# A change to a kernel

A Trainium2 kernel in raw Bass for eight cores. Each change is traced through the code before it is run; then its result is given, and at the end why.

## The inputs

The reference program's inputs, by name, type and shape, before any split over the cores:

~~~text
L0_attn_hidden_states: float32 [1, 2048, 128]
L0_attn_Wq: float32 [128, 128]
L0_attn_bq: float32 [128]
L0_attn_Wk: float32 [128, 128]
L0_attn_bk: float32 [128]
L0_attn_Wv: float32 [128, 128]
L0_attn_bv: float32 [128]
L0_attn_Wo: float32 [128, 128]
L0_attn_bo: float32 [128]
L0_attn_rel_W: float32 [3, 256]
L0_attn_rel_b: float32 [3]
L0_attn_logical_bias: float32 [16, 3]
L0_attn_gate_W: float32 [16, 128]
L0_attn_gate_b: float32 [16]
L0_ffn_Wr1: float32 [128, 64]
L0_ffn_br1: float32 [64]
L0_ffn_ln_scale: float32 [64]
L0_ffn_ln_bias: float32 [64]
L0_ffn_Wr2: float32 [64, 8]
L0_ffn_br2: float32 [8]
L0_ffn_W1: float32 [8, 128, 1024]
L0_ffn_b1: float32 [8, 1024]
L0_ffn_W2: float32 [8, 512, 128]
L0_ffn_b2: float32 [8, 128]
~~~

## The kernel

This version passes the check below. Parts that the changes do not touch are left out, as marked.

~~~python
from contextlib import ExitStack
from dataclasses import dataclass
import concourse.bass as bass
from concourse import mybir
F32 = mybir.dt.float32
F16 = mybir.dt.float16
I32 = mybir.dt.int32
ALU = mybir.AluOpType
ACT = mybir.ActivationFunctionType
AX_X = mybir.AxisListType.X
P = 128
NCORES = 8
S, D = 2048, 128
H, HD = 16, 8
# ... lines 15 to 17 left out
NS = 512
FC = S // NS
CT = NS // P
GROUPS, SIDES, GH = 4, 2, 2
SIDE = P // SIDES
PIECE = GH * HD
LOW_QUERIES, SHIFT_ROW, LOW_KEYS = PIECE, 2 * PIECE, 3 * PIECE
SHIFT_ROWS = 2 * GH
SHIFT_UNIT = 32.0
UQ = P // GH
UNITS = OWN // UQ
# ... lines 29 to 35 left out
HALVES = 2
# ... lines 37 to 39 left out
VG, VH = 4, 2
VP = H // VH
VW = VH * HD + 1
# ... lines 43 to 50 left out
FIRST = [("ident", P), ("wkC", D), ("bkC", 1), ("wqS", GROUPS * P),
         ("bqS", GROUPS), ("qmask", 1), ("zmask", GH), ("relI", 3), ("relJ", 3), ("gateT", 2 * H), ("relb", 3),
         ("gateb", H), ("gateb2", HPS), ("bias", 3 * BH)]
LATER = [("wvT", D), ("woT", GH * D), ("bv", VP * HD), ("bo", D), ("diag", IB), ("wr1", R1), ("br1", R1), ("lns", R1), ("lnb", R1),
         ("wr2", E), ("br2", E), ("b2", D), ("before", E * E), ("b1", E * 2 * FT)]
AT, n = {}, 0
for _name, _w in FIRST + LATER:
    AT[_name] = slice(n, n + _w)
# ... lines 59 to 62 left out
def build(nc, x, consts, w1, w2, out):
# ... lines 64 to 66 left out
    with ctx:
        def sb(name, shape, dt, c=ctx):
            return c.enter_context(nc.sbuf_tensor(name, shape, dt))
        def sem(name, c=ctx):
            return c.enter_context(nc.semaphore(name))
        psS = ctx.enter_context(nc.psum_tensor("psS", [P, 2, 2 * NS], F32))
        psO = ctx.enter_context(nc.psum_tensor("psO", [P, NS], F32))
        psM = ctx.enter_context(nc.psum_tensor("psM", [P, 2, NS], F32))
        psX = ctx.enter_context(nc.psum_tensor("psX", [P, NS], F32))
        banks = [psS[:, 0, 0:NS], psS[:, 0, NS:], psS[:, 1, 0:NS], psS[:, 1, NS:],
                 psO[:, :], psM[:, 0, :], psM[:, 1, :], psX[:, :]]
# ... lines 78 to 108 left out
def variance_and_bits(nc, dve, done, eps, g, t):
    variance_with_eps(nc, done, eps, g, slice(t, t + 1))
# ... lines 111 to 137 left out
def layer(nc, sb, sem, g):
    C, xs, banks, cst = g["C"], g["xs"], g["banks"], g["cst"]
    psS, psO, psM, psX = g["psS"], g["psO"], g["psM"], g["psX"]
    stats, mv, rstd, offset = g["stats"], g["mv"], g["rstd"], g["offset"]
    p_dram, a_dram, w1, w2, out = g["p_dram"], g["a_dram"], g["w1"], g["w2"], g["out"]
    with ExitStack() as ctx:
# ... lines 144 to 147 left out
        V = sb("V", [P, T, H // VH, VW], F32, ctx)
# ... lines 149 to 151 left out
        zm = sb("zm", [P, GH], F16, ctx)
        qum = sb("qum", [P, GROUPS, OWN], F16, ctx)
        qud = sb("qud", [P, GROUPS, OWN], F16, ctx)
        qb = sb("qb", [P, UNITS, GROUPS, GH, UQ], F16, ctx)
# ... lines 156 to 182 left out
        osb = sb("osb", [P, VH * P], F32, ctx)
        den = sb("den", [P, VH, VG], F32, ctx)
        att = sb("att", [P, VP, HD], F32, ctx)
        attT = sb("attT", [VP * HD, GH, P], F32, ctx)
# ... lines 187 to 209 left out
        names = ["first", "later", "bn", "rs", "xn", "xn_act", "tr", "xt", "kc", "kh", "kl", "units", "w_small", "w_q",
# ... lines 211 to 213 left out
                 "exps", "av", "osb", "o_ps", "den", "att", "attb", "aT_ps", "aT", "y_ps", "bo", "y", "st",
# ... lines 215 to 220 left out
        for half in range(HALVES):
            s[f"k_in{half}"] = sem(f"a_k_in{half}", ctx)
            for w in range(P // UQ):
                for v in range(SIDES):
                    s[f"st_in{half}{w}{v}"] = sem(f"a_st_in{half}{w}{v}", ctx)
                    if half:
                        s[f"st_late{half}{w}{v}"] = sem(f"a_st_late{half}{w}{v}", ctx)
        for w in range(P // UQ):
# ... lines 229 to 233 left out
        UB = UQ // IB // SIDES
        ST_INS = 16 * 2
        W2_PIECES = 4
        QSCALE = float(HD) ** -0.5
# ... lines 238 to 249 left out
        def cols(c):
            return slice(c * NS, (c + 1) * NS)
        def unit(n):
            return divmod(n, P // UQ)
        def relation_sums(t, c):
            half, at = divmod(c, FC // HALVES)
            return prob[:, t, half, :, at * NS:(at + 1) * NS]
# ... lines 257 to 260 left out
        WHOLE = slice(0, CW)
        QUARTERS = (slice(0, NS), slice(NS, CW))
        def place(t, c, cols=None):
            return 2 * (0 if (t, c) == (0, 0) else 3 + c if t == 1 else 1 + QUARTERS.index(cols))
        max_banks = (psM[:, 0, :], psM[:, 1, :], psX[:, :])
# ... lines 266 to 269 left out
        with nc.Block() as block:
            @block.sync
            def _(sp):
# ... lines 273 to 276 left out
                def stack_keys(half):
                    sp.wait_ge(s["kl"], 2 * (half + 1))
                    here = slice(half * CW, (half + 1) * CW)
                    for first, part in ((0, kh), (LOW_QUERIES, kh), (LOW_KEYS, kl)):
                        for v in range(SIDES):
                            sp.dma_start(kst[v * SIDE + first:v * SIDE + first + PIECE, :, here],
                                         part[v * SIDE:(v + 1) * SIDE, here]).then_inc(s[f"k_in{half}"], 16)
# ... lines 284 to 287 left out
                def write_parts(t, c, w, cols=WHOLE):
                    k, mine = half_of(t, c), slice(w * UQ, (w + 1) * UQ)
                    sp.dma_start(p_dram[k, mine, :, cols], pp[mine, k % 2, :, cols]).then_inc(s[f"p_out{w}"], 16)
                def read_stack(t, c, w, written, cols=WHOLE, landed="st_in"):
                    k, mine = half_of(t, c), slice(w * UQ, (w + 1) * UQ)
                    whole = p_dram[k, mine, :, cols].rearrange("(b v i) a n -> v (i a) b n", v=SIDES, i=IB)
                    high = p_dram[k, mine, 0:4:2, cols].rearrange("(b v i) r n -> v (i r) b n", v=SIDES, i=IB)
                    blocks = slice(w * UB, (w + 1) * UB)
# ... lines 296 to 320 left out
                def load_w1(e):
# ... lines 322 to 330 left out
                    for half in range(2):
                        here = slice(half * F, (half + 1) * F)
                        sp.dma_start(w1raw[e % 2][:, here], w1[e, :, here]).then_inc(s[f"w1_in{e % 2}{half}"], 16)
                    sp.wait_ge(s[f"w1_in{e % 2}0"], 16 * (e // 2 + 1))
                def load_w2(i):
# ... lines 336 to 339 left out
                    some = slice(i * E // W2_PIECES, (i + 1) * E // W2_PIECES)
# ... lines 341 to 346 left out
                for half in range(HALVES):
                    sp.wait_ge(s[f"k_in{half}"], K_INS)
# ... lines 349 to 397 left out
            def _(pool):
# ... lines 399 to 404 left out
                nc.gpsimd.tensor_tensor(wnat[:, 0:2], C("relI")[:, 0:2], C("relI")[:, 2:3].to_broadcast([P, 2]),
                                        ALU.subtract).then_inc(s["w_nat"], 1)
                nc.gpsimd.tensor_copy(wnat[:, 2:], C("gateT")).then_inc(s["w_nat"], 1)
                nc.gpsimd.tensor_tensor(drb[:, :], C("relb")[:, 0:2], C("relb")[:, 2:3].to_broadcast([P, 2]),
                                        ALU.subtract).then_inc(s["w_nat"], 1)
                J = C("relJ")
                nc.gpsimd.tensor_tensor(dJ[:, 0:2], J[:, 0:2], J[:, 2:3].to_broadcast([P, 2]), ALU.subtract).then_inc(s["w_small"], 1)
                nc.gpsimd.tensor_tensor(dJ[:, 2:3], J[:, 1:2], J[:, 0:1], ALU.subtract).then_inc(s["w_small"], 1)
                L = C("bias").rearrange("p (r h) -> p r h", h=BH)
                nc.gpsimd.tensor_tensor(dL[:, 0:2, :], L[:, 0:2, :], L[:, 2:3, :].to_broadcast([P, 2, BH]),
# ... lines 415 to 425 left out
                nc.gpsimd.memset(V[:, :, :, VW - 1:VW], 1.0).then_inc(s["v_ones"], 1)
# ... lines 427 to 429 left out
                def diagonal(n):
                    t, w = unit(n)
                    blocks = slice(n * UB, (n + 1) * UB)
                    rows = slice(w * UB * H, (w + 1) * UB * H)
                    nc.gpsimd.tensor_tensor(
                        acur[:, t, rows, :],
                        ast[:, blocks, :].rearrange("p b (h a) -> p (b h) a", a=1).to_broadcast([P, UB * H, IB]),
                        diag[:, :].rearrange("p (a i) -> p a i", a=1).to_broadcast([P, UB * H, IB]),
# ... lines 438 to 457 left out
                def queries(n):
                    full = [P, GROUPS, GH, UQ]
                    mine = qud[:, :, n * UQ:(n + 1) * UQ]
                    nc.gpsimd.tensor_tensor(qb[:, n], mine.rearrange("p g (a i) -> p g a i", a=1).to_broadcast(full),
                                            zm[:, :].rearrange("p (a z b) -> p a z b", a=1, b=1).to_broadcast(full),
# ... lines 463 to 467 left out
                for r in range(2):
                    nc.gpsimd.tensor_tensor(gated[:, :, r, :], gate, dL[:, r:r + 1, 0:H].to_broadcast([P, QT, H]),
                                            ALU.mult).then_inc(s["gate"], 1)
                nc.gpsimd.tensor_tensor(gtop[:, :, :], gate2, dL[:, 2:3, H:].to_broadcast([P, UNITS, HPS]),
                                        ALU.mult).then_inc(s["gate"], 1)
                pool.wait_ge(s["gate"], 3)
                for t in range(QT):
                    twice = gated[:, t, :, :].rearrange("p r (a h) -> p r a h", a=1).to_broadcast([P, 2, 2, H])
                    nc.gpsimd.tensor_copy(gparts[:, 0, t], twice).then_inc(s["gparts"], 1)
                for t in range(QT):
                    twice = gated[:, t, :, :].rearrange("p r (a h) -> p r a h", a=1).to_broadcast([P, 2, 2, H])
# ... lines 479 to 500 left out
                nc.gpsimd.tensor_tensor(xs[:, 0:QT, :], xs[:, 0:QT, :],
                                        C("bo").rearrange("p (a d) -> p a d", a=1).to_broadcast([P, QT, D]),
# ... lines 503 to 506 left out
                def split_w1(e):
                    raw = w1raw[e % 2]
                    for half in range(2):
                        pool.wait_ge(s[f"w1_in{e % 2}{half}"], 16 * (e // 2 + 1))
# ... lines 511 to 527 left out
            def _(act):
                act.dma_start(cst[:, 0:N_FIRST], g["consts"][:, 0:N_FIRST]).then_inc(s["first"], 16)
                act.preload_act_table_set("natural_log_exp_and_others")
                def root(c):
                    rough_root(nc, act, s["rs"], g, slice(CT * c, CT * (c + 1)), ROOT_STEPS * c)
                def normalize(c):
                    act.wait_ge(s["rs"], ROOT_STEPS * (c + 1))
                    for t in range(CT * c + ON_DVE, CT * (c + 1)):
                        nc.scalar.activation(xn[:, t, :], xs[:, t, :], ACT.Identity, bias=offset[:, t:t + 1],
                                             scale=rstd[:, t:t + 1]).then_inc(s["xn_act"], 1)
# ... lines 538 to 574 left out
                def values(c):
                    act.wait_ge(s["v_ps"], c + 1)
                    nc.scalar.copy(V[:, CT * c:CT * (c + 1), :, 0:VW - 1],
                                   banks[VALUES[c % 2]].rearrange("p (t g n) -> p t g n", t=CT, g=H // VH)).then_inc(s["v"], 1)
                root(0)
                normalize(0)
                root(1)
                tokens(0)
                normalize(1)
# ... lines 584 to 586 left out
                normalize(2)
                root(3)
                normalize(3)
# ... lines 590 to 611 left out
                def top_columns(n):
# ... lines 613 to 615 left out
                    for z in range(GH):
                        half = slice(z * UQ, (z + 1) * UQ)
                        nc.scalar.activation(
                            shpad[half, :, :].rearrange("p g (v r) -> p g v r", v=SIDES)[:, :, :, SHIFT_ROW + GH + z],
                            gtop[half, n, :].rearrange("p (g v) -> p g v", v=SIDES), ACT.Copy,
                            scale=-1.0).then_inc(s["sh_top"], 1)
                def shift_rows(n):
# ... lines 623 to 625 left out
                    nc.scalar.activation(qb[row:row + SHIFT_ROWS, n].rearrange("p g z i -> p (g z i)"),
                                         psX[row:row + SHIFT_ROWS, :], ACT.Copy,
# ... lines 628 to 638 left out
                def copy_outputs(n):
# ... lines 640 to 642 left out
                    nc.scalar.copy(osb[:, :], psO[:, 0:VH * P]).then_inc(s["osb"], 1)
                def copy_transposed(n):
# ... lines 645 to 648 left out
                    nc.scalar.copy(attT[:, :, w * UQ:(w + 1) * UQ],
                                   psX[0:VP * HD, 2 * P:3 * P].rearrange("p (z i) -> p z i", z=GH)).then_inc(s["aT"], 1)
                def copy_tokens(t):
# ... lines 652 to 655 left out
                def column_root(roots):
                    rough_root(nc, act, s[roots], g, slice(0, 1))
# ... lines 658 to 685 left out
                beside.update({ROUTE_AT["copy_tokens"]: (copy_tokens, 0), ROUTE_AT["router_gelu"]: (router_gelu, 0),
                               ROUTE_AT["copy_hidden"]: (copy_hidden, 0), ROUTE_AT["sigmoid"]: (sigmoid, 0),
                               ROUTE_AT["token_statistics"] + 1: (column_root, "rs0"),
                               ROUTE_AT["router_statistics"] + 1: (column_root, "hrs0")})
                for k in range(STEPS):
# ... lines 691 to 694 left out
                    if n > 0 and j == OUT_TRANSPOSE_AT - 1:
# ... lines 696 to 705 left out
                beside = {LAST_AT["copy_transposed"]: copy_transposed, LAST_AT["copy_tokens"]: copy_tokens,
# ... lines 707 to 713 left out
            def _(dve):
                def statistics(c):
# ... lines 716 to 725 left out
                    return slice(CT * c, CT * (c + 1))
                def normalize(c):
                    tiles = slice(CT * c, CT * (c + 1))
                    dve.wait_ge(s["rs"], ROOT_STEPS * c + 6)
                    nc.vector.scalar_tensor_tensor(offset[:, tiles], mv[:, tiles, 0], -1.0, rstd[:, tiles], ALU.mult,
                                                   ALU.mult).then_inc(s["rs"], 1)
                    for t in range(CT * c, CT * c + ON_DVE):
                        nc.vector.tensor_scalar(xn[:, t, :], xs[:, t, :], mv[:, t, 0:1], rstd[:, t:t + 1],
                                                ALU.subtract, ALU.mult).then_inc(s["xn"], 1)
                def root(c):
                    newton_root(nc, dve, s["rs"], g, slice(CT * c, CT * (c + 1)), ROOT_STEPS * c)
# ... lines 737 to 742 left out
                for c in range(FC):
                    if c + 1 < FC:
                        tiles = statistics(c + 1)
                    if c == 3:
                        low_keys(0)
                    root(c)
                    normalize(c)
                    if c + 1 < FC:
                        variance_with_eps(nc, s["rs"], LN_EPS, g, tiles)
                low_keys(1)
                dve.wait_ge(s["w_small"], 4)
                nc.vector.scalar_tensor_tensor(dL[:, 2, :], dL[:, 0, :], 0.0, dL[:, 1, :], ALU.max, ALU.max).then_inc(s["w_top"], 1)
                dve.wait_ge(s["nat_ps"], 1)
                dve.wait_ge(s["w_nat"], 3)
                nat = banks[NATURAL][:, 0:QT * (2 + H)].rearrange("p (t n) -> p t n", t=QT)
                nc.vector.tensor_tensor(alpha[:, :, :], nat[:, :, 0:2],
                                        drb[:, :].rearrange("p (a n) -> p a n", a=1).to_broadcast([P, QT, 2]),
                                        ALU.add).then_inc(s["nat"], 1)
                nc.vector.tensor_tensor(gate, nat[:, :, 2:],
                                        C("gateb").rearrange("p (a n) -> p a n", a=1).to_broadcast([P, QT, H]),
                                        ALU.add).then_inc(s["nat"], 1)
                nat2 = banks[NATURAL][:, P:P + UNITS * HPS].rearrange("p (n h) -> p n h", n=UNITS)
                nc.vector.tensor_tensor(gate2, nat2,
                                        C("gateb2").rearrange("p (a n) -> p a n", a=1).to_broadcast([P, UNITS, HPS]),
                                        ALU.add).then_inc(s["nat"], 1)
                dve.wait_ge(s["nat"], 1)
                nc.vector.tensor_scalar(turn[:, :, 0:2], alpha[:, :, :], -1.0, None, ALU.mult).then_inc(s["turn"], 1)
                nc.vector.tensor_tensor(turn[:, :, 2], alpha[:, :, 1], alpha[:, :, 0], ALU.subtract).then_inc(s["turn"], 1)
                nc.vector.tensor_tensor(turn[:, :, 3], alpha[:, :, 0], alpha[:, :, 1], ALU.subtract).then_inc(s["turn"], 1)
                for gr in range(GROUPS):
                    dve.wait_ge(s["qum"], gr // 2 * 2 + 2)
                    nc.vector.scalar_tensor_tensor(qud[:, gr, :], banks[OWN_QUERIES[gr // 2]][:, gr % 2 * OWN:(gr % 2 + 1) * OWN],
                                                   bqs[:, gr:gr + 1], qum[:, gr, :], ALU.add,
                                                   ALU.subtract).then_inc(s["qud"], 1)
                def sums(c):
                    dve.wait_ge(s["ex"], EXPS * c + 4)
                    a = relation_sums(0, c)
                    nc.vector.tensor_tensor(a, a, ex[:, 0, c % 2, :, :], ALU.add).then_inc(s["add0"], 1)
                    dve.wait_ge(s["add0"], c + 1)
                    nc.vector.tensor_scalar(a, a, CAP, None, ALU.min).then_inc(s["sum0"], 1)
                def cap(c):
                    dve.wait_ge(s["add_last"], c - FC // HALVES + 1)
                    a = relation_sums(0, c)
                    nc.vector.tensor_scalar(a, a, CAP, None, ALU.min).then_inc(s["sum0"], 1)
                def maxima(lo, hi):
                    for m in range(lo, min(hi, MAXS)):
                        dve.wait_ge(s["mxs"], m + 1)
                        nc.vector.reduce_max(mx[:, m:m + 1], psM[:, m % 2, :], AX_X).then_inc(s["mxused"], 1)
                def maximum(job):
                    if job.first:
                        dve.wait_ge(s["sh"], GH * job.unit)
                    dve.wait_ge(s["mxs"], job.done)
                    nc.vector.reduce_max(mx[:, job.m:job.m + 1], max_banks[job.bank], AX_X).then_inc(s["mxused"], 1)
                def shift(n):
                    dve.wait_ge(s["mxused"], MAXS * (n + 1))
                    dve.wait_ge(s["zero_sh"], 1)
                    if n > 0:
                        dve.wait_ge(s["sh_ps"], n)
                    for z in range(GH):
                        half = slice(z * UQ, (z + 1) * UQ)
                        nc.vector.tensor_reduce(
                            shpad[half, :, :].rearrange("p g (v r) -> p g v r", v=SIDES)[:, :, :, SHIFT_ROW + z],
                            mx[half, :].rearrange("p (c g v) -> p g v c", c=FC, v=SIDES), AX_X, ALU.max,
                            negate=True).then_inc(s["sh"], 1)
                def shift_rows(n):
                    dve.wait_ge(s["sh_ps"], n + 1)
                    dve.wait_ge(s["qb"], n + 1)
# ... lines 810 to 831 stand in the diff
                    nc.vector.tensor_tensor(xs[:, t, :], xs[:, t, :], psX[:, 3 * P:], ALU.add).then_inc(s["y"], 1)
                    dve.wait_ge(s["y"], t + 1)
                    nc.vector.bn_stats(stats[:, t, :], xs[:, t, :]).then_inc(s["st"], 1)
                def token_statistics(t):
                    dve.wait_ge(s["st"], t + 1)
                    nc.vector.bn_aggr(mv[:, t, :], stats[:, t, :]).then_inc(s[f"ag{t}"], 1)
                    dve.wait_ge(s[f"ag{t}"], 1)
                    if t == 0:
                        variance_with_eps(nc, s["rs0"], LN_EPS, g, slice(0, 1))
                    else:
                        variance_and_bits(nc, dve, s[f"rs{t}"], LN_EPS, g, t)
                def token_root(t):
                    guess_root(nc, dve, s[f"rs{t}"], g, t)
                def normalize_tokens(t):
                    dve.wait_ge(s[f"rs{t}"], ROOTED_STEPS[t])
                    nc.vector.tensor_scalar(xn2[:, t, :], xs[:, t, :], mv[:, t, 0:1], rstd[:, t:t + 1],
                                            ALU.subtract, ALU.mult).then_inc(s["xn2"], 1)
                def low_tokens(t):
                    dve.wait_ge(s["x_hi"], t + 1)
                    nc.vector.tensor_tensor(xp[:, 1, t, :], xT2[:, t, :], xp[:, 0, t, :], ALU.subtract).then_inc(s["x_lo"], 1)
                def router_statistics(t):
                    dve.wait_ge(s["h_ps"], t + 1)
                    done = s[f"h{t}"]
                    nc.vector.tensor_tensor(hr[:, t, :], banks[ROUTE[t]][:, P:P + R1], C("br1"), ALU.add).then_inc(done, 1)
                    dve.wait_ge(done, 1)
                    nc.vector.bn_stats(stats[:, t, :], hr[:, t, :]).then_inc(done, 1)
                    dve.wait_ge(done, 2)
                    dve.wait_ge(s["xn2"], t + 1)
                    nc.vector.bn_aggr(mv[:, t, :], stats[:, t, :]).then_inc(done, 1)
                def router_variance(t):
                    dve.wait_ge(s[f"h{t}"], 3)
                    if t == 0:
                        variance_with_eps(nc, s["hrs0"], ROUTER_EPS, g, slice(0, 1))
                    else:
                        variance_and_bits(nc, dve, s[f"hrs{t}"], ROUTER_EPS, g, t)
                def router_root(t):
                    guess_root(nc, dve, s[f"hrs{t}"], g, t)
                def normalize_router(t):
                    done, h = s[f"h{t}"], hr[:, t, :]
                    dve.wait_ge(s[f"hrs{t}"], ROOTED_STEPS[t])
                    nc.vector.tensor_scalar(h, h, mv[:, t, 0:1], rstd[:, t:t + 1], ALU.subtract, ALU.mult).then_inc(done, 1)
                    dve.wait_ge(done, 4)
                    nc.vector.tensor_tensor(h, h, C("lns"), ALU.mult).then_inc(done, 1)
                    dve.wait_ge(done, 5)
                    nc.vector.tensor_tensor(h, h, C("lnb"), ALU.add).then_inc(done, 1)
                def before_gelu():
                    done, h = s["h0"], hr[:, 0, :]
                    dve.wait_ge(done, 6)
                    nc.vector.tensor_tensor(hu[:, :], h, h, ALU.mult).then_inc(done, 1)
                    dve.wait_ge(done, 7)
                    nc.vector.tensor_scalar(hu[:, :], hu[:, :], GELU_CUBE, 1.0, ALU.mult, ALU.add).then_inc(done, 1)
                    dve.wait_ge(done, 8)
                    nc.vector.tensor_tensor(hu[:, :], hu[:, :], h, ALU.mult).then_inc(done, 1)
                def after_gelu():
                    done = s["h0"]
                    dve.wait_ge(s["gelu_exp"], 1)
                    nc.vector.tensor_scalar(hu[:, :], hu[:, :], 1.0, CAP, ALU.add, ALU.min).then_inc(done, 1)
                    dve.wait_ge(done, 10)
                    nc.vector.reciprocal(hu[:, :], hu[:, :]).then_inc(done, 1)
                    dve.wait_ge(done, 11)
                    nc.vector.tensor_tensor(hg[:, 0, :], hr[:, 0, :], hu[:, :], ALU.mult).then_inc(s["hg0"], 1)
                def rank(t):
                    done, l = s[f"r{t}"], lgt[:, t, :]
                    dve.wait_ge(s["l_ps"], t + 1)
                    if t > 0:
# ... lines 897 to 899 left out
                    mine = l.rearrange("p (e a) -> p e a", a=1).to_broadcast([P, E, E])
                    other = l.rearrange("p (a e) -> p a e", a=1).to_broadcast([P, E, E])
# ... lines 902 to 907 left out
                    nc.vector.tensor_tensor(flat(same), flat(same), C("before"), ALU.mult).then_inc(done, 1)
# ... lines 909 to 918 left out
                def compare(t):
                    done, l = s[f"r{t}"], lgt[:, t, :]
                    dve.wait_ge(done, 8)
                    nc.vector.reduce_sum(row[:, t:t + 1], apart[:, t, :], AX_X).then_inc(done, 1)
                    dve.wait_ge(done, 9)
                    nc.vector.scalar_tensor_tensor(apart[:, t, :], l, 2.0, row[:, t:t + 1].to_broadcast([P, E]), ALU.mult,
                                                   ALU.subtract).then_inc(done, 1)
                def weigh(t):
                    done, a = s[f"r{t}"], apart[:, t, :]
                    dve.wait_ge(s["sig"], t + 1)
                    if t == 0:
                        nc.vector.tensor_scalar(a, a, 1.0, CAP, ALU.add, ALU.min).then_inc(done, 1)
                        dve.wait_ge(done, 11)
                        nc.vector.reciprocal(a, a).then_inc(done, 1)
                    else:
                        nc.vector.tensor_scalar(a, a, 0.5, 0.5, ALU.mult, ALU.add).then_inc(done, 2)
                    dve.wait_ge(done, 12)
                    nc.vector.tensor_tensor(wts[:, t, :], a, chosen[:, t, :], ALU.mult).then_inc(s[f"w{t}"], 1)
                    dve.wait_ge(s[f"w{t}"], 1)
                    nc.vector.tensor_scalar(down_wts[:, t, :], wts[:, t, :], 1.0 / WSCALE, None, ALU.mult).then_inc(s["wd"], 1)
                def copy_weights(t):
                    dve.wait_ge(s["wT_ps"], t + 1)
                    nc.vector.tensor_copy(wtT[:, t, :], banks[ROUTE[t]][0:E, 0:P]).then_inc(s["wT"], 1)
                def add_b2(t):
                    dve.wait_ge(s["b2_ps"], t + 1)
                    if t > 0:
                        dve.wait_ge(s["acc"], B2_BEFORE)
                    nc.vector.tensor_tensor(xs[:, t, :], xs[:, t, :], banks[ROUTE[t]][:, 2 * P:3 * P], ALU.add).then_inc(s["b2_in"], 1)
                def gated_hidden(n):
                    t, e, ft, to = hidden(n)
                    dve.wait_ge(s["x1ps"], n + 1)
                    dve.wait_ge(s["gl"], n + 1)
                    if ft == 0 and to >= 2:
                        dve.wait_ge(s["yps"], to - 1)
                    nc.vector.scalar_tensor_tensor(hid[:, to % 2, ft, :], banks[X1_BANKS[n % PACE]][:, 0:P],
                                                   b1s[:, e, ft:ft + 1], G[:, n % PACE, :], ALU.add,
                                                   ALU.mult).then_inc(s["hd"], 1)
                def gather(to):
                    t, e = divmod(to, E)
                    dve.wait_ge(s["yps"], to + 1)
                    if e == 0:
                        dve.wait_ge(s["wd"], t + 1)
                    if to in (0, B2_BEFORE):
                        dve.wait_ge(s["b2_in"], t + 1)
                    else:
                        dve.wait_ge(s["acc"], to)
                    nc.vector.scalar_tensor_tensor(xs[:, t, :], banks[SUM_BANK][:, 0:P], down_wts[:, t, e:e + 1], xs[:, t, :],
                                                   ALU.mult, ALU.add).then_inc(s["acc"], 1)
                sums(0)
                low_keys(2)
                maxima(0, 2)
                low_keys(3)
                sums(1)
                maxima(2, CAP_AT[0])
                cap(2)
                maxima(CAP_AT[0], CAP_AT[1])
                cap(3)
                maxima(CAP_AT[1], MAXS)
                shift(0)
                shift_rows(0)
                dve.wait_ge(s["v"], FC)
                nc.vector.memset(psO[:, :], 0.0).then_inc(s["zero_o"], 1)
                for k in range(STEPS):
                    n, j = divmod(k, T)
                    if n + 1 < UNITS and j == SHIFT_AT:
                        shift(n + 1)
                    for job in MAXIMA_AT[k]:
                        maximum(job)
# ... lines 987 to 993 stand in the diff
                        token_statistics(0)
                    if k == ROUTE_AT["token_root"]:
                        improve_column(nc, dve, s["rs0"], g, 0)
                    if k == ROUTE_AT["normalize_tokens"]:
                        normalize_tokens(0)
                    if k == ROUTE_AT["low_tokens"]:
                        low_tokens(0)
                    if k == ROUTE_AT["router_statistics"]:
                        router_statistics(0)
                        router_variance(0)
                    if k == ROUTE_AT["normalize_router"]:
                        improve_column(nc, dve, s["hrs0"], g, 0)
                        normalize_router(0)
                        before_gelu()
                    if k == ROUTE_AT["after_gelu"]:
                        after_gelu()
                    if k == ROUTE_AT["rank"]:
                        rank(0)
                        count(0)
                        choose(0)
                        compare(0)
                    if k == ROUTE_AT["weigh"]:
                        weigh(0)
                copy_weights(0)
                add_b2(0)
                last = QT - 1
                beside = {LAST_AT["residual"]: residual, LAST_AT["token_statistics"]: token_statistics,
                          LAST_AT["token_root"]: token_root, LAST_AT["normalize_tokens"]: normalize_tokens,
                          LAST_AT["low_tokens"]: low_tokens, LAST_AT["router_statistics"]: router_statistics,
                          LAST_AT["router_variance"]: router_variance, LAST_AT["router_root"]: router_root,
                          LAST_AT["normalize_router"]: normalize_router, LAST_AT["rank"]: rank, LAST_AT["count"]: count,
                          LAST_AT["choose"]: choose, LAST_AT["compare"]: compare, LAST_AT["weigh"]: weigh,
                          LAST_AT["copy_weights"]: copy_weights, LAST_AT["add_b2"]: add_b2}
                for n in range(HIDDEN):
                    t, e, ft, to = hidden(n)
                    gated_hidden(n)
                    if n == LAST_AT["normalize"]:
                        normalize(UNITS - 1)
                    if n in beside:
                        beside[n](last)
                    if ft == FT - 2 and to > 0:
                        gather(to - 1)
                gather(QT * E - 1)
            @block.tensor
            def _(pe):
                pe.wait_ge(s["first"], 16)
                def tokens(c):
                    for t in range(CT * c, CT * (c + 1)):
                        i = t - CT * c
                        if i < ON_DVE:
                            pe.wait_ge(s["xn"], ON_DVE * c + i + 1)
                        else:
                            pe.wait_ge(s["xn_act"], (CT - ON_DVE) * c + i - ON_DVE + 1)
                        if c >= 2 and t == CT * c:
                            pe.wait_ge(s["xt"], c - 1)
                        ins = nc.tensor.transpose(banks[TRANSPOSED[c % 2]][:, t % CT * P:(t % CT + 1) * P], xn[:, t, :], C("ident"))
                    ins.then_inc(s["tr"], 1)
                def keys(c):
                    pe.wait_ge(s["xt"], c + 1)
                    nc.tensor.matmul(banks[KEYS[c]], C("wkC"), xT[:, cols(c)], start=True, stop=True).then_inc(s["kc"], 1)
                def natural():
                    pe.wait_ge(s["w_nat"], 3)
                    for t in range(QT):
                        ins = nc.tensor.matmul(banks[NATURAL][:, t * (2 + H):(t + 1) * (2 + H)], xT[:, t * P:(t + 1) * P],
                                               wnat[:, 0:2 + H], start=True, stop=True)
                    for n in range(UNITS):
                        for z in range(GH):
                            ins = nc.tensor.matmul(banks[NATURAL][z * UQ:(z + 1) * UQ, P + n * HPS:P + (n + 1) * HPS],
                                                   xT[:, n * UQ:(n + 1) * UQ],
# ... lines 1063 to 1088 left out
                def max_product(n, m, out):
                    c, gr, v = max_of(m)
                    side = slice(v * SIDE, (v + 1) * SIDE)
# ... lines 1092 to 1108 left out
                def shift_transpose(n):
# ... lines 1110 to 1112 left out
                    pe.wait_ge(s["sh"], GH * (n + 1))
                    pe.wait_ge(s["sh_top"], GH * (n + 1))
                    for gr in range(GROUPS):
                        ins = nc.tensor.transpose(psX[:, gr * P:(gr + 1) * P], shpad[:, gr, :], C("ident"))
# ... lines 1117 to 1119 left out
                def bias(k, block, v, own):
# ... lines 1121 to 1124 left out
                    side, b, at = slice(rows * SIDE, rows * SIDE + ROWS), w * UB + block, (SIDES * block + rows) * IB
# ... lines 1126 to 1157 left out
                def product(k, gr, v):
                    n, j = divmod(k, T)
                    side = slice(v * SIDE, (v + 1) * SIDE)
# ... lines 1161 to 1190 left out
                def times_v(k):
# ... lines 1192 to 1195 left out
                    for a in range(VP // VG):
                        for r in range(VG):
                            at = a * VG + r
                            ins = nc.tensor.matmul(psO[32 * r:32 * r + VW, a * P:(a + 1) * P], V[:, j, at, :],
# ... lines 1200 to 1202 left out
                def outputs(n):
# ... lines 1204 to 1206 left out
                    for a in range(VP // VG):
                        ins = nc.tensor.transpose(psX[:, a * P:(a + 1) * P], osb[:, a * P:(a + 1) * P], C("ident"))
                    ins.then_inc(s["o_ps"], 1)
                def out_transpose(n):
                    pe.wait_ge(s["attb"], n + 1)
                    nc.tensor.transpose(psX[0:VP * HD, 2 * P:3 * P], att[:, :, :].rearrange("p h d -> p (h d)"),
                                        C("ident")).then_inc(s["aT_ps"], 1)
                def out_project(t):
                    pe.wait_ge(s["aT"], 2 * (t + 1))
                    wo = C("woT").rearrange("p (z d) -> p z d", z=GH)
                    for z in range(GH):
                        ins = nc.tensor.matmul(psX[:, 3 * P:], attT[:, z, :], wo[0:VP * HD, z, :], start=z == 0, stop=z == GH - 1)
# ... lines 1219 to 1241 left out
                def up(n):
# ... lines 1243 to 1251 left out
                    for half, done, used, bank in ((1, "x2ps", "gl", X2_BANKS[n % PACE]), (0, "x1ps", "hd", X1_BANKS[n % PACE])):
                        if n >= PACE:
                            pe.wait_ge(s[used], n - PACE + 1)
                        here = slice(half * F + ft * P, half * F + (ft + 1) * P)
# ... lines 1256 to 1321 left out
                pe.wait_ge(s["ex"], EXPS * FC)
                keep_busy(BUSY_BANKS[1], WARM[1])
                shift_transpose(0)
                keep_busy(BUSY_BANKS[1], WARM[2])
                for k in range(2):
                    own_biases(k)
                beside = {ROUTE_AT["transpose_tokens"]: transpose_tokens, ROUTE_AT["router_hidden"]: router_hidden,
                          ROUTE_AT["transpose_hidden"]: transpose_hidden, ROUTE_AT["router_logits"]: router_logits}
                for k in range(STEPS):
                    n, j = divmod(k, T)
                    jobs = MAXIMA_AT[k]
                    if k > 1 and jobs:
                        scores_beside_maxima(k, *jobs[:SIDES])
                        jobs = jobs[SIDES:]
                    else:
                        if k > 1:
                            other_biases(k - 1)
                            own_biases(k)
                        products(k)
                        if k == 0:
                            other_biases(0)
                        for job in jobs[:SIDES]:
                            maximum(job)
                        jobs = jobs[SIDES:]
                    if k == 2:
                        pe.wait_ge(s["zero_o"], 1)
                    if k > 1:
                        times_v(k - 2)
                    for job in jobs:
                        maximum(job)
                    if n > 0 and j == OUTPUTS_AT:
                        outputs(n - 1)
                    if n > 0 and j == OUT_TRANSPOSE_AT:
                        out_transpose(n - 1)
                    if n > 0 and n % 2 == 0 and j == PROJECT_AT:
                        out_project(n // 2 - 1)
                    if n + 1 < UNITS and j == SHIFT_AT:
                        shift_transpose(n + 1)
                    if k in beside:
                        beside[k](0)
                other_biases(STEPS - 1)
                times_v(STEPS - 2)
                up(0)
                times_v(STEPS - 1)
                transpose_weights(0)
                up(1)
                weighted_b2(0)
                outputs(UNITS - 1)
                beside = {LAST_AT["out_transpose"]: out_transpose, LAST_AT["out_project"]: out_project,
                          LAST_AT["transpose_tokens"]: transpose_tokens, LAST_AT["router_hidden"]: router_hidden,
                          LAST_AT["transpose_hidden"]: transpose_hidden, LAST_AT["router_logits"]: router_logits,
                          LAST_AT["transpose_weights"]: transpose_weights, LAST_AT["weighted_b2"]: weighted_b2}
                for n in range(2, HIDDEN):
                    t, e, ft, to = hidden(n)
                    up(n)
                    if to > 0:
                        for part in DOWN_AT[ft]:
                            down(to - 1, part)
                    if n in beside:
                        beside[n](UNITS - 1 if n == LAST_AT["out_transpose"] else QT - 1)
                for part in range(FT):
                    down(QT * E - 1, part)
def x_view(x):
    return x.rearrange("(t p) d -> p t d", p=P)
# ... lines 1386 to 1392 stand in the diff
@dataclass
class Maximum:
    unit: int
    m: int
    bank: int
    first: bool
    free: int
    done: int
def maxima_jobs():
    at, done, used = [[] for _ in range(STEPS)], MAXS, [MAXS - 1, MAXS, 0]
    for n in range(1, UNITS):
        begin = 0 if n == 1 else T * (n - 2) + SHIFT_AT
        lone = LONE_AT if n == 1 else ()
        pairs = PAIRS - len(lone) // SIDES
        for p in range(pairs):
            k = begin + p
            places = [(SIDES * p + v, v) for v in (1, 0)]
            if k in lone:
                places.append((SIDES * pairs + lone.index(k), THIRD))
            for m, bank in places:
                done += 1
                at[k].append(Maximum(n, m, bank, not at[k] and p == 0, used[bank], done))
                used[bank] = done
    return at
MAXIMA_AT = maxima_jobs()
ROUTE_AT = {"token_statistics": 39, "token_root": 41, "normalize_tokens": 46, "transpose_tokens": 49, "copy_tokens": 49,
            "low_tokens": 50, "router_hidden": 51, "router_statistics": 51, "normalize_router": 53, "router_gelu": 57,
            "after_gelu": 57, "transpose_hidden": 60, "copy_hidden": 60, "router_logits": 61, "rank": 61, "sigmoid": 63,
            "weigh": 63}
LAST_AT = {"normalize": 1, "out_transpose": 4, "copy_transposed": 4, "out_project": 5, "residual": 5, "token_statistics": 6,
           "token_root": 7, "normalize_tokens": 13, "transpose_tokens": 15, "copy_tokens": 15, "low_tokens": 16,
           "router_hidden": 17, "router_statistics": 17, "router_variance": 18, "router_root": 19, "normalize_router": 25,
           "router_gelu": 27, "transpose_hidden": 29, "copy_hidden": 29, "router_logits": 31, "rank": 31, "count": 32,
           "choose": 33, "compare": 34, "sigmoid": 36, "weigh": 37, "transpose_weights": 40, "copy_weights": 40,
           "weighted_b2": 43, "add_b2": 43}
CAP_AT = (24, 29)
WARM = (1, 3, 4, 0)
B2_BEFORE = (LAST_AT["add_b2"] - 2) // FT
DOWN_AT = ((), (0, 1), (2, 3), ())
_NAMES = ["attn_Wq", "attn_bq", "attn_Wk", "attn_bk", "attn_Wv", "attn_bv", "attn_Wo", "attn_bo", "attn_rel_W",
          "attn_rel_b", "attn_logical_bias", "attn_gate_W", "attn_gate_b", "ffn_Wr1", "ffn_br1", "ffn_ln_scale",
          "ffn_ln_bias", "ffn_Wr2", "ffn_br2", "ffn_b1", "ffn_b2"]
def kernel(**inputs):
    import numpy as np
    import concourse.bacc as bacc
    from concourse.bass_utils import run_bass_kernel_spmd
    g = {n: np.asarray(inputs["L0_" + n]) for n in _NAMES}
    packed = np.zeros((P, N_CONST), np.float32)
    def put(name, a):
        packed[:, AT[name]] = a
    put("wvT", g["attn_Wv"].T)
    def by_tile(a):
        return a.reshape(SIDES, GROUPS, GH, HD, -1)
    put("wkC", by_tile(g["attn_Wk"]).transpose(0, 2, 3, 1, 4).reshape(D, D).T)
    put("bkC", by_tile(g["attn_bk"]).transpose(0, 2, 3, 1, 4).reshape(D, 1))
    wo = g["attn_Wo"].T.reshape(VP, GH, HD, D).transpose(0, 2, 1, 3)
    packed[:VP * HD, AT["woT"]] = wo.reshape(VP * HD, GH * D)
    def by_side(a):
        return a.reshape(SIDES, GROUPS, GH, -1).transpose(2, 1, 0, 3)
    gate_w = by_side(g["attn_gate_W"]).reshape(H, D)
    put("gateT", np.concatenate([g["attn_gate_W"], gate_w]).T)
    put("relI", g["attn_rel_W"][:, :D].T)
    put("relJ", g["attn_rel_W"][:, D:].T)
    wq = by_tile(g["attn_Wq"]).reshape(SIDES, GROUPS, PIECE, D).transpose(1, 0, 2, 3)
    bq = by_tile(g["attn_bq"]).reshape(SIDES, GROUPS, PIECE, 1).transpose(1, 0, 2, 3)
    wq_rows = np.zeros((GROUPS, SIDES, 4, PIECE, D), np.float32)
    bq_rows = np.zeros((GROUPS, SIDES, 4, PIECE, 1), np.float32)
    for piece in (0, 1, 3):
        wq_rows[:, :, piece] = wq
        bq_rows[:, :, piece] = bq
    put("wqS", wq_rows.reshape(GROUPS * P, D).T)
    put("bqS", bq_rows.reshape(GROUPS, P).T)
    low = np.zeros((SIDES, 4, PIECE), np.float32)
    low[:, 1] = 1
    put("qmask", low.reshape(P, 1))
    put("zmask", np.tile(np.repeat(np.eye(GH, dtype=np.float32), HD, axis=0), (P // PIECE, 1)))
    put("gateb2", np.repeat(by_side(g["attn_gate_b"]).reshape(GH, HPS), UQ, axis=0))
    bias = g["attn_logical_bias"]
    sides = np.repeat(by_side(bias).reshape(GH, HPS, 3).transpose(0, 2, 1), UQ, axis=0)
    put("bias", np.concatenate([np.broadcast_to(bias.T, (P, 3, H)), sides], 2).reshape(P, -1))
    bv = g["attn_bv"].reshape(VP, GH, HD).transpose(1, 0, 2)
    put("bv", np.repeat(bv.reshape(GH, VP * HD), UQ, axis=0))
    for name, src in (("bo", "attn_bo"), ("relb", "attn_rel_b"), ("gateb", "attn_gate_b"),
                      ("br1", "ffn_br1"), ("lns", "ffn_ln_scale"), ("lnb", "ffn_ln_bias"), ("br2", "ffn_br2")):
        put(name, g[src][None, :])
    put("ident", np.eye(P, dtype=np.float32))
    eye = np.eye(IB, dtype=np.float32)
    side_rows = np.zeros((SIDE, IB), np.float32)
    side_rows[0:WHOLE_ROWS] = np.repeat(eye, 4, axis=0)
    side_rows[WHOLE_ROWS:ROWS] = np.repeat(eye, 2, axis=0)
    put("diag", np.tile(side_rows, (SIDES, 1)))
    put("wr1", g["ffn_Wr1"])
    packed[:R1, AT["wr2"]] = g["ffn_Wr2"]
    packed[:E, AT["b2"]] = g["ffn_b2"]
# ... lines 1487 to 1498 left out
~~~

## The check

Each version is built for the chip and then run in the instruction-level simulator with its race detector on. The run must end, and the outputs must be finite and agree with the reference within bounds. A version can fail by a data race, a semaphore race, a deadlock, NaN or inf, wrong values, a read of memory that it has not written, or a refusal by the build. The simulator fills memory that was never written with NaN and refuses most reads of bytes that still belong to an earlier tile.

## Change 1, to the kernel above

~~~diff
--- before.py
+++ after.py
@@ -810,22 +810,29 @@
                     nc.vector.tensor_scalar(qb[SHIFT_ROW:SHIFT_ROW + SHIFT_ROWS, n].rearrange("p g z i -> p (g z i)"),
                                             psX[SHIFT_ROW:SHIFT_ROW + SHIFT_ROWS, :], 1.0 / SHIFT_UNIT, None,
                                             ALU.mult).then_inc(s["shrow"], 1)
-                def normalize(n):
+                def output_sums(n):
                     dve.wait_ge(s["o_ps"], n + 1)
                     if n > 0:
                         dve.wait_ge(s["aT_ps"], n)
+                    sums_of = psX[:, 0:VH * P].rearrange("p (a r w) -> p a r w", a=VP // VG, r=VG)[:, :, :, VW - 1]
+                    nc.vector.reciprocal(den[:, :, :], sums_of).then_inc(s["den"], 1)
+                def divide(n, z):
+                    dve.wait_ge(s["den"], n + 1)
                     v = psX[:, 0:VH * P].rearrange("p (a r w) -> p a r w", a=VP // VG, r=VG)
-                    nc.vector.reciprocal(den[:, :, :], v[:, :, :, VW - 1]).then_inc(s["den"], 1)
-                    dve.wait_ge(s["den"], n + 1)
-                    for z in range(GH):
-                        half = slice(z * UQ, (z + 1) * UQ)
-                        nc.vector.tensor_tensor(att[half, :, :].rearrange("p (a r) d -> p a r d", a=VP // VG),
-                                                v[half, :, :, z * HD:(z + 1) * HD],
-                                                den[half, :, :].rearrange("p a (r b) -> p a r b", b=1)
-                                                .to_broadcast([UQ, VP // VG, VG, HD]), ALU.mult).then_inc(s["att"], 1)
+                    half = slice(z * UQ, (z + 1) * UQ)
+                    nc.vector.tensor_tensor(att[half, :, :].rearrange("p (a r) d -> p a r d", a=VP // VG),
+                                            v[half, :, :, z * HD:(z + 1) * HD],
+                                            den[half, :, :].rearrange("p a (r b) -> p a r b", b=1)
+                                            .to_broadcast([UQ, VP // VG, VG, HD]), ALU.mult).then_inc(s["att"], 1)
+                def add_bv(n):
                     dve.wait_ge(s["att"], GH * (n + 1))
                     a = att[:, :, :].rearrange("p h d -> p (h d)")
                     nc.vector.tensor_tensor(a, a, C("bv"), ALU.add).then_inc(s["attb"], 1)
+                def normalize(n):
+                    output_sums(n)
+                    for z in range(GH):
+                        divide(n, z)
+                    add_bv(n)
                 def residual(t):
                     dve.wait_ge(s["y_ps"], t + 1)
                     dve.wait_ge(s["bo"], 1)
@@ -987,7 +994,11 @@
                     if n + 1 < UNITS and j == SHIFT_AT:
                         shift_rows(n + 1)
                     if n > 0 and j == OUTPUTS_AT:
-                        normalize(n - 1)
+                        output_sums(n - 1)
+                    if n > 0 and OUTPUTS_AT < j <= OUTPUTS_AT + GH:
+                        divide(n - 1, j - OUTPUTS_AT - 1)
+                    if n > 0 and j == OUTPUTS_AT + GH + 1:
+                        add_bv(n - 1)
                     if n > 0 and n % 2 == 0 and j == PROJECT_AT:
                         residual(n // 2 - 1)
                     if k == ROUTE_AT["token_statistics"]:
@@ -1386,7 +1397,7 @@
 def max_of(m):
     c, rest = divmod(m, SIDES * GROUPS)
     return c, rest // SIDES, rest % SIDES
-OUTPUTS_AT, OUT_TRANSPOSE_AT, PROJECT_AT = 2, 4, 6
+OUTPUTS_AT, OUT_TRANSPOSE_AT, PROJECT_AT = 2, 6, 8
 SHIFT_AT = 14
 LONE_AT = (3, 6, 9, 12)
 THIRD = 2
~~~

### Trace

1. The diff, hunk by hunk.
 - Hunk 1 (DVE): `normalize(n)` is split into `output_sums(n)` (reads psX, writes `den`, increments `den`), `divide(n, z)` (reads psX and `den`, writes half of `att`, increments `att`) and `add_bv(n)` (in place on `att`, increments `attb`). A wrapper `normalize` calls all of them.
 - Hunk 2 (DVE step loop): the call at `j == OUTPUTS_AT` becomes `output_sums` at that j, one `divide` at each of the next GH values of j, and `add_bv` at `OUTPUTS_AT + GH + 1`.
 - Hunk 3 (constants): `OUT_TRANSPOSE_AT` goes from 4 to 6 and `PROJECT_AT` from 6 to 8. `OUTPUTS_AT` stays 2. These move steps on PE, ACT and DVE.

2. Loop sizes. `S = 2048` and `P = 128`, and `divmod(k, T)` uses T token tiles, so T = 16. `UQ = P // GH` = 64. The definition of OWN is left out. S over NCORES gives 256, so QT = 2, UNITS = 4 and STEPS = 64. That agrees with `ROUTE_AT` ending at 63 and with `wait_ge(s["aT"], 2 * (t + 1))`.

3. Waits of the split function. The old order was o_ps, aT_ps, reciprocal, den, two multiplies, att, add. In the new text `output_sums` holds `o_ps` and `aT_ps`, `divide` holds `dve.wait_ge(s["den"], n + 1)`, and `add_bv` holds `dve.wait_ge(s["att"], GH * (n + 1))`. No wait is lost, and the `den` wait now occurs once per z, which is harmless.

4. Trips of the new schedule. For n = 1 (k = 16 to 31): k=18 `output_sums(0)`, k=19 `divide(0,0)`, k=20 `divide(0,1)`, k=21 `add_bv(0)`. The condition `OUTPUTS_AT < j <= OUTPUTS_AT + GH` gives j = 3, 4 and z = 0, 1. For n = 3: k = 50, 51, 52, 53 act on unit 2. Unit 3 goes through `normalize(UNITS - 1)` in the tail. The `att` count is 2 per unit and `attb` is 1 per unit, as before.

5. Does the next unit's reciprocal overwrite `den` while a divide still reads it? `add_bv(n)` waits for `att` to reach GH*(n+1) before the next `output_sums` is issued on the same queue, so both divides are complete. Nor does `divide(n, 0)` overwrite `att` under the transpose of unit n-1: `dve.wait_ge(s["aT_ps"], n)` stands ahead of it in program order.

6. psX is one bank, and the DVE now reads it from j = 2 to j = 4. Which PE writes could fall there?
 - `out_transpose(n-1)` waits `attb >= n`, which follows both divides.
 - `out_project` comes after that and waits for `aT`.
 - The third maxima bank is psX, but `lone = LONE_AT if n == 1` places those jobs at k = 3, 6, 9, 12, inside unit 0, where no outputs step exists.
 - `shift_transpose(n+1)` comes at j = 14, behind `out_transpose` on PE. MATMULs start and complete in program order by the Trainium skill's TensorE page, and its write needs the DVE's `attb` to have been passed already.
 No printed PE write meets the longer read.

7. ACT and psX. The printed `if n > 0 and j == OUT_TRANSPOSE_AT - 1` now fires at j = 5, but its body is left out, so what it does is not determined. `copy_transposed` reads psX at 2P:3P, and its waits are left out. It is meant to follow `aT_ps`, which cannot rise before `attb`. No fault can be shown here.

8. Operands. `sums_of` is the same view of psX as before with an index applied. `divide` has one PSUM tensor input (v) and one SBUF input (`den`), within the limit of one PSUM tensor input per Vector instruction. Partitions 64 to 127 for z = 1 are unchanged. These forms were already legal.

9. Moving `PROJECT_AT`. On DVE: `if n > 0 and n % 2 == 0 and j == PROJECT_AT: residual(n // 2 - 1)`. The only n that qualifies is 2. The old k was 2*16 + 6 = 38. The new k is 2*16 + 8 = 40.

10. Who depends on `residual(0)`? It ends with `nc.vector.bn_stats(stats[:, t, :], xs[:, t, :]).then_inc(s["st"], 1)`. The consumer is `token_statistics(t)`, which begins with `dve.wait_ge(s["st"], t + 1)`. Its call is `if k == ROUTE_AT["token_statistics"]: token_statistics(0)`, and `"token_statistics": 39` lies in the table that the diff does not alter. Previously residual(0) at k=38 preceded the wait at k=39. Now the wait `st >= 1` is issued at k=39 and the increment stands at k=40 on the same DVE stream.

11. Could another instruction raise `st` by k=39? The printed increments of `s["st"]` are in `residual` alone. The opening layer-norm statistics have their body left out, but the name list has a separate `bn` for them, and `st` follows `y` in the list. An early increment would also make `wait_ge(s["st"], t + 1)` useless as the guard of the printed bn_stats. The remaining residual call, `LAST_AT["residual"]`, is in the tail, later still. Nothing visible raises `st` earlier.

12. Does the DVE's wait block the issue of residual(0)? Yes: the wait and the bn_stats are in one engine's instruction stream, so the sequencer stops at k=39 and never reaches k=40. PE can still run `out_project(0)` at its own k=40 if its other inputs arrive, raising `y_ps`, but no DVE instruction is left to consume it. ACT's `column_root` at `ROUTE_AT["token_statistics"] + 1` = 40 works on `rs0`, which the stopped `token_statistics(0)` would have started. PE stalls once it needs a DVE maximum for unit 3, through the `mxused` wait or `sh`. `shift(3)` at k = 46 never comes.

13. Other relative orders. `out_transpose(1)` at k=38 precedes `out_project(0)` at k=40 on PE, and `add_bv(1)` at DVE k=37 precedes both. These are consistent. Only the fixed table entry 39 is overtaken.

14. Weighing. The data paths of the split are ordered by `den`, `att`, `attb` and `aT_ps`, and no race shows up to k=38. The inversion of residual(0) and token_statistics(0) does not depend on timing: the DVE waits for an increment that stands behind it in its own queue, on every schedule. The forecast is that the run stops with the engines waiting for ever. What remains uncertain is the left-out lines, such as an unseen increment of `st`.

Verdict before the run: it deadlocks (chance of passing: 3 in 100).

### Result

The version deadlocked.

~~~text
DeadlockException: Deadlock detected!
simulate(): machine quiescent with 58 timeline(s) still parked — deadlock:
  core 0 I-1523: parked on SemWait { wait: SyncWait { sync_type: semaphore, id: 167, ant_name: Some("a_st"), wait_mode: sem_ge_imm, wait_value: Some(1), wait_reg: None }, receive_overhead_ns: 7 }
  core 0 I-232: parked on SemWait { wait: SyncWait { sync_type: semaphore, id: 198, ant_name: Some("a_acc"), wait_mode: sem_ge_imm, wait_value: Some(8), wait_reg: None }, receive_overhead_ns: 0 }
  core 0 I-3812: parked on SemWait { wait: SyncWait { sync_type: semaphore, id: 146, ant_name: Some("a_mxused"), wait_mode: sem_ge_imm, wait_value: Some(117), wait_reg: None }, receive_overhead_ns: 29 }
[cut]
~~~

## Trying a fix

Step 10 found it: the `a_st` wait for 1 on core 0 is `token_statistics(0)` at k=39, ahead of `residual(0)` at k=40. `a_mxused` at 117 and `a_acc` at 8 follow from it. `PROJECT_AT` must be 7, which keeps the split and the later transpose.

~~~diff
--- before.py
+++ after.py
@@ -1398,5 +1398,5 @@
     c, rest = divmod(m, SIDES * GROUPS)
     return c, rest // SIDES, rest % SIDES
-OUTPUTS_AT, OUT_TRANSPOSE_AT, PROJECT_AT = 2, 6, 8
+OUTPUTS_AT, OUT_TRANSPOSE_AT, PROJECT_AT = 2, 6, 7
 SHIFT_AT = 14
 LONE_AT = (3, 6, 9, 12)
~~~

Both calls now fall at k=39, and the DVE loop prints `residual` before `token_statistics`, so `st` rises first. On PE the transpose at k=38 still precedes `out_project(0)` at k=39. The remaining risk is ACT's left-out placing of the copy into `attT`, now one step closer. The wait for 117 belongs to PE's k=41, so PE had already passed its projection in the failed run, which makes that risk small. Chance of passing: 93 in 100.

The patched version passed the check.

The pass confirms that `residual(0)` at k=39, ahead of `token_statistics(0)`, cures the fault; the patched version was not run on a chip. It gives up one of the two steps between `out_transpose` and `out_project`. "`PROJECT_AT` must be 7" is too strong: 6 gives k=38, and a later `ROUTE_AT` entry would also restore the order. PE's k=41 and the link to `a_acc` rest on left-out lines.

## Why change 1 failed

The rule comes from the code: one engine's stream cannot pass a wait whose count can only be reached by an increment that it issues later. The old kernel was protected by 38, the step of `residual(0)`, coming before 39, the step of `token_statistics(0)`. A chip would hang too. The Trainium skill's page on debugging hangs lists unsatisfiable semaphore waits as a cause.

The trace in hindsight. The forecast was right, by the real cause, and steps 9, 10 and 12 decided it. Step 11 rested partly on left-out lines, namely the opening statistics, and on the name list. The parked `a_st` wait for 1 settles that no unseen increment raised it. Step 12 left open whether the tensor queue would stop on `mxused` or `sh`; the message points to `mxused`. Step 7 left the activation body at j = 5 open, and the patched version, which keeps that position, raised no complaint. The trace named no second fault, and the run of the patched version showed none.

To carry over. When a schedule constant such as `PROJECT_AT` moves a step that increments a semaphore, recompute its absolute loop index and compare it with every fixed table index whose step waits for that semaphore on the same engine. At an equal index the order of the calls in the loop body decides. A cycle of waits can also run through another engine, so follow those waits too.
